# A change to a kernel

A Trainium2 kernel in Tile for eight cores. Each change is traced through the code before it is run; then its result is given, and at the end why.

## The inputs

From the reference program:

~~~python
kernel_name = 'mk_conv_attn_hybrid_d2_conv_nchw512_r4_565495'
~~~

The reference program's inputs, by name, type and shape, before any split over the cores:

~~~text
x: bfloat16 [8, 128, 16, 16]
L0_conv_wq: bfloat16 [64, 128]
L0_conv_bq: bfloat16 [64]
L0_conv_wk: bfloat16 [64, 128]
L0_conv_bk: bfloat16 [64]
L0_conv_wv: bfloat16 [128, 128]
L0_conv_wkm: bfloat16 [1, 128]
L0_conv_bkm: bfloat16 [1]
L0_conv_gamma: bfloat16 [1]
L1_attn_q_w: bfloat16 [128, 128]
L1_attn_q_b: bfloat16 [128]
L1_attn_k_w: bfloat16 [128, 128]
L1_attn_k_b: bfloat16 [128]
L1_attn_v_w: bfloat16 [128, 128]
L1_attn_v_b: bfloat16 [128]
L1_attn_out_w: bfloat16 [128, 128]
L1_attn_out_b: bfloat16 [128]
L1_ffn_router_w: bfloat16 [128, 8]
L1_ffn_w1: bfloat16 [8, 128, 256]
L1_ffn_w2: bfloat16 [8, 256, 128]
L1_ffn_w3: bfloat16 [8, 128, 256]
~~~

## The kernel

This version passes the check below. Lines that stand in the diff are not repeated here, as marked.

~~~python
import math
from concourse import bass, mybir
from concourse.libnrt import (
    PhysicalAddress,
    get_dma_mask_from_physical,
    logical_to_physical_core_id,
)
BF = mybir.dt.bfloat16
F32 = mybir.dt.float32
ALU = mybir.AluOpType
ACT = mybir.ActivationFunctionType
AX = mybir.AxisListType
def input_shard_spec():
    return {}
def kernel(tc, ins, outs):
# ... lines 16 to 45 stand in the diff
            ab[n] = load(nc.gpsimd, f"{n}_b", [128, 1], ins[f"L1_attn_{n}_b"].rearrange("(p o) -> p o", o=1))
        ob = load(nc.gpsimd, "out_b", [1, 128], ins["L1_attn_out_b"].rearrange("(o p) -> o p", o=1))
        rw = load(nc.gpsimd, "rw", [128, 8], ins["L1_ffn_router_w"][:, :])
# ... lines 49 to 287 stand in the diff
~~~

## The check

Each version is built for the chip and then run in the instruction-level simulator with its race detector on. The run must end, and the outputs must be finite and agree with the reference within bounds. A version can fail by a data race, a semaphore race, a deadlock, NaN or inf, wrong values, a read of memory that it has not written, or a refusal by the build. The simulator fills memory that was never written with NaN and refuses most reads of bytes that still belong to an earlier tile. Tile gives a tile its slot at its first write; tiles of one tag take their slots in the order in which the code first writes them, while other ready work may be reordered; a deadlock over slots is found when the kernel is built.

## Change 1, to the kernel above

~~~diff
--- before.py
+++ after.py
@@ -16,30 +16,39 @@
     nc = tc.nc
     out = outs[0]
     x = ins["x"].rearrange("b c h w -> c b (h w)")
-    pid = nc.vector.partition_id()
     with (
         tc.tile_pool(name="const", bufs=1) as cp,
         tc.tile_pool(name="work", bufs=1) as wp,
-        tc.tile_pool(name="psum", bufs=8, space=bass.MemoryType.PSUM) as pp,
+        tc.tile_pool(name="psc", bufs=4, space=bass.MemoryType.PSUM) as pc,
+        tc.tile_pool(name="psm", bufs=3, space=bass.MemoryType.PSUM) as pm,
+        tc.tile_pool(name="psy", bufs=1, space=bass.MemoryType.PSUM) as py,
     ):
-        def bank(dt=F32):
-            n = 512 if dt == F32 else 1024
-            return pp.tile([128, n], dt, tag="ps", name="ps")
+        def cbank(dt=F32):
+            return pc.tile([128, 512 if dt == F32 else 1024], dt, tag="c", name="c")
+        def mbank():
+            return pm.tile([128, 512], F32, tag="m", name="m")
+        def wt(shape, dt, name):
+            return wp.tile(shape, dt, name=name)
         def load(eng, name, shape, src, dt=BF):
             t = cp.tile(shape, dt, name=name)
             eng.dma_start(out=t[:], in_=src)
             return t
+        pid = nc.vector.partition_id()
+        nc.scalar.preload_act_table_set("natural_log_exp_and_others")
+        xh = [cp.tile([128, 4, 256], BF, name=f"xh{i}") for i in range(2)]
         wq = load(nc.sync, "wq", [64, 128], ins["L0_conv_wq"][:, :])
-        xall = cp.tile([128, 8, 256], BF, name="xall")
-        nc.scalar.dma_start(out=xall[:, 0:4, :], in_=x[:, 0:4, :])
-        nc.sync.dma_start(out=xall[:, 4:8, :], in_=x[:, 4:8, :])
-        wk = load(nc.gpsimd, "wk", [64, 128], ins["L0_conv_wk"][:, :])
+        wk = load(nc.scalar, "wk", [64, 128], ins["L0_conv_wk"][:, :])
+        nc.gpsimd.dma_start(out=xh[0][:], in_=x[:, 0:4, :])
+        nc.sync.dma_start(out=xh[1][:], in_=x[:, 4:8, :])
+        bq = load(nc.scalar, "bq", [64, 1], ins["L0_conv_bq"].rearrange("(p o) -> p o", o=1))
+        wkm = load(nc.scalar, "wkm", [128, 1], ins["L0_conv_wkm"].rearrange("o c -> c o"))
         wv = load(nc.sync, "wv", [128, 128], ins["L0_conv_wv"][:, :])
-        bq = load(nc.gpsimd, "bq", [64, 1], ins["L0_conv_bq"].rearrange("(p o) -> p o", o=1))
-        wkm = load(nc.gpsimd, "wkm", [128, 1], ins["L0_conv_wkm"].rearrange("o c -> c o"))
-        gam = load(nc.gpsimd, "gam", [128, 1], ins["L0_conv_gamma"][:].partition_broadcast(128))
-        aw = {}
-        ab = {}
+        gam = load(nc.sync, "gam", [128, 1], ins["L0_conv_gamma"][:].partition_broadcast(128))
+        ident = cp.tile([128, 128], BF, name="ident")
+        nc.vector.memset(ident[:], 1.0)
+        nc.gpsimd.affine_select(out=ident[:], in_=ident[:], compare_op=ALU.is_equal, fill=0.0,
+                                base=0, pattern=[[-1, 128]], channel_multiplier=1)
+        aw, ab = {}, {}
         for n in ("q", "k", "v", "out"):
             aw[n] = load(nc.sync, f"{n}_w", [128, 128], ins[f"L1_attn_{n}_w"][:, :])
         for n in ("q", "k", "v"):
@@ -49,239 +58,308 @@
         w1 = load(nc.sync, "w1", [128, 8, 256], ins["L1_ffn_w1"].rearrange("e d f -> d e f"))
         w3 = load(nc.sync, "w3", [128, 8, 256], ins["L1_ffn_w3"].rearrange("e d f -> d e f"))
         w2 = load(nc.sync, "w2", [128, 8, 2, 128], ins["L1_ffn_w2"].rearrange("e (p j) d -> p e j d", j=2))
-        ident = cp.tile([128, 128], BF, name="ident")
-        nc.gpsimd.memset(ident[:], 1.0)
-        nc.gpsimd.affine_select(out=ident[:], in_=ident[:], compare_op=ALU.is_equal, fill=0.0,
-                                base=0, pattern=[[-1, 128]], channel_multiplier=1)
-        identh = cp.tile([128, 128], BF, name="identh")
-        nc.vector.tensor_scalar_mul(identh[:], ident[:], 0.5)
-        identf = cp.tile([128, 128], F32, name="identf")
-        nc.vector.tensor_copy(identf[:], ident[:])
-        blk = cp.tile([128, 128], BF, name="blk")
-        nc.gpsimd.memset(blk[:], 1.0)
-        nc.gpsimd.affine_select(out=blk[:].rearrange("p (h d) -> p h d", d=16), in_=blk[:].rearrange("p (h d) -> p h d", d=16),
-                                compare_op=ALU.is_ge, fill=0.0, base=0, pattern=[[-16, 8], [0, 16]], channel_multiplier=1)
-        nc.gpsimd.affine_select(out=blk[:].rearrange("p (h d) -> p h d", d=16), in_=blk[:].rearrange("p (h d) -> p h d", d=16),
-                                compare_op=ALU.is_ge, fill=0.0, base=15, pattern=[[16, 8], [0, 16]], channel_multiplier=-1)
-        wd = cp.tile([128, 8, 128], BF, name="wd")
-        for d in range(8):
-            nc.gpsimd.tensor_scalar(wd[:, d, :], blk[:], math.cos(math.pi / 16 * d), 1.0, ALU.mult, ALU.mult)
-        ones = cp.tile([1, 128], BF, name="ones")
-        nc.vector.memset(ones[:], 1.0)
-        eps5 = cp.tile([128, 1], F32, name="eps5")
-        nc.vector.memset(eps5[:], 1e-5)
-        every = cp.tile([128, 8, 256], BF, name="every")
-        nc.gpsimd.memset(every[:], 0.0)
-        mt_ps = bank()
-        nc.tensor.matmul(mt_ps[:, 0:128], lhsT=wq[:], rhs=wk[:], start=True, stop=True)
-        nc.tensor.matmul(mt_ps[:, 128:129], lhsT=wk[:], rhs=bq[:], start=True, stop=True)
-        mt = cp.tile([128, 128], BF, name="mt")
-        nc.vector.tensor_scalar_mul(mt[:], mt_ps[:, 0:128], 0.125)
-        u = cp.tile([128, 1], F32, name="u")
-        nc.vector.scalar_tensor_tensor(u[:], mt_ps[:, 128:129], 0.125, wkm[:], ALU.mult, ALU.add)
-        wt_ps = bank(BF)
-        gamf = cp.tile([128, 1], F32, name="gamf")
-        nc.vector.tensor_copy(gamf[:], gam[:])
-        nc.tensor.transpose(wt_ps[:, 0:128], wv[:], ident[:])
-        wvT = cp.tile([128, 128], BF, name="wvT")
-        nc.vector.tensor_scalar_mul(wvT[:], wt_ps[:, 0:128], gamf[:])
-        wt2_ps = bank(BF)
-        awT = cp.tile([128, 4, 128], BF, name="awT")
-        for i, n in enumerate(("q", "k", "v", "out")):
-            nc.tensor.transpose(wt2_ps[:, i * 128:(i + 1) * 128], aw[n][:], ident[:])
-        nc.scalar.copy(awT[:].rearrange("p a b -> p (a b)"), wt2_ps[:, 0:512])
-        abf = cp.tile([128, 3], F32, name="abf")
-        for i, n in enumerate(("q", "k", "v")):
-            nc.vector.tensor_copy(abf[:, i:i + 1], ab[n][:])
-        xown = wp.tile([128, 8, 32], BF, name="xown")
-        nc.vector.tensor_copy(xown[:, 0:4, :], xall[:, 0:4, bass.ds(pid * 32, 32)])
-        nc.vector.tensor_copy(xown[:, 4:8, :], xall[:, 4:8, bass.ds(pid * 32, 32)])
-        xo = xown[:].rearrange("p b m -> p (b m)")
-        g_ps = bank()
-        nc.tensor.matmul(g_ps[:, 0:256], lhsT=mt[:], rhs=xo, start=True, stop=True)
-        g = wp.tile([128, 256], BF, name="g")
-        nc.vector.tensor_scalar_add(g[:], g_ps[:, 0:256], u[:])
-        sim = bank()
-        for b in range(8):
-            g2, j = divmod(b, 4)
-            nc.tensor.matmul(sim[32 * j:32 * j + 32, g2 * 256:(g2 + 1) * 256],
-                             lhsT=g[:, b * 32:(b + 1) * 32], rhs=xall[:, b, :], start=True, stop=True)
-        nmax = wp.tile([128, 2], F32, name="nmax")
-        nc.vector.tensor_reduce(nmax[:], sim[:].rearrange("p (g n) -> p g n", g=2), axis=AX.X, op=ALU.max, negate=True)
-        P = wp.tile([128, 2, 256], BF, name="P")
-        ssum = wp.tile([128, 2], F32, name="ssum")
-        for g2 in range(2):
-            nc.scalar.activation(P[:, g2, :], sim[:, g2 * 256:(g2 + 1) * 256], ACT.Exp, bias=nmax[:, g2:g2 + 1],
-                                 accum_out=ssum[:, g2:g2 + 1])
-        rs = wp.tile([128, 2], F32, name="rs")
-        nc.vector.reciprocal(rs[:], ssum[:])
-        vT = wp.tile([128, 8, 2, 128], BF, name="vT")
-        for q4 in range(4):
-            v_ps = bank()
-            for i in range(4):
-                b, h = divmod(q4 * 4 + i, 2)
-                nc.tensor.matmul(v_ps[:, i * 128:(i + 1) * 128], lhsT=xall[:, b, h * 128:(h + 1) * 128],
-                                 rhs=wvT[:], start=True, stop=True)
-            dst = vT[:, 2 * q4:2 * q4 + 2, :, :].rearrange("p a h o -> p (a h o)")
-            if q4 % 2:
-                nc.vector.tensor_copy(dst, v_ps[:])
-            else:
-                nc.scalar.copy(dst, v_ps[:])
-        xT_ps = bank(BF)
-        for g2 in range(2):
-            nc.tensor.transpose(xT_ps[:, g2 * 128:(g2 + 1) * 128], xo[:, g2 * 128:(g2 + 1) * 128], ident[:])
-        xT = wp.tile([128, 2, 128], BF, name="xT")
-        nc.vector.tensor_copy(xT[:].rearrange("p a b -> p (a b)"), xT_ps[:, 0:256])
-        PT = wp.tile([128, 4, 128], BF, name="PT")
-        pt_ps = bank(BF)
-        for i in range(4):
-            g2, h = divmod(i, 2)
-            nc.tensor.transpose(pt_ps[:, i * 128:(i + 1) * 128], P[:, g2, h * 128:(h + 1) * 128], ident[:])
-        nc.vector.tensor_copy(PT[:, 0:2, :].rearrange("p a b -> p (a b)"), pt_ps[:, 0:256])
-        nc.vector.tensor_copy(PT[:, 2:4, :].rearrange("p a b -> p (a b)"), pt_ps[:, 256:512])
-        x1 = wp.tile([128, 2, 128], F32, name="x1")
-        for g2 in range(2):
-            av = bank()
-            for j in range(4):
-                b = 4 * g2 + j
-                for h in range(2):
-                    nc.tensor.matmul(av[32 * j:32 * j + 32, 0:128], lhsT=PT[:, 2 * g2 + h, 32 * j:32 * j + 32],
-                                     rhs=vT[:, b, h, :], start=(h == 0), stop=(h == 1))
-            nc.vector.scalar_tensor_tensor(x1[:, g2, :], av[:, 0:128], rs[:, g2:g2 + 1], xT[:, g2, :], ALU.mult, ALU.add)
-        def layernorm(src, tag):
-            st = wp.tile([128, 2, 6], F32, name=f"st{tag}")
-            mv = wp.tile([128, 2, 2], F32, name=f"mv{tag}")
-            for g2 in range(2):
-                nc.vector.bn_stats(st[:, g2, :], src[:, g2, :])
-                nc.vector.bn_aggr(mv[:, g2, :], st[:, g2, :])
-            ln = wp.tile([128, 2], F32, name=f"ln{tag}")
-            rstd = wp.tile([128, 2], F32, name=f"rstd{tag}")
-            nc.scalar.activation(ln[:], mv[:, :, 1], ACT.Ln, bias=eps5[:])
-            nc.scalar.activation(rstd[:], ln[:], ACT.Exp, scale=-0.5)
-            xn = wp.tile([128, 2, 128], BF, name=f"xn{tag}")
-            for g2 in range(2):
-                nc.vector.tensor_scalar(xn[:, g2, :], src[:, g2, :], mv[:, g2, 0:1], rstd[:, g2:g2 + 1],
-                                        ALU.subtract, ALU.mult)
-            t_ps = bank(BF)
-            for g2 in range(2):
-                nc.tensor.transpose(t_ps[:, g2 * 128:(g2 + 1) * 128], xn[:, g2, :], ident[:])
-            xnT = wp.tile([128, 256], BF, name=f"xnT{tag}")
-            nc.vector.tensor_copy(xnT[:], t_ps[:, 0:256])
-            return xnT
-        lnT = layernorm(x1, "a")
-        qkv = {}
-        for i, n in enumerate(("k", "q", "v")):
-            wi = ("q", "k", "v").index(n)
-            ps = bank()
-            nc.tensor.matmul(ps[:, 0:256], lhsT=awT[:, wi, :], rhs=lnT[:], start=True, stop=True)
-            t = wp.tile([128, 256], BF, name=f"t_{n}")
-            if n == "q":
-                nc.vector.tensor_scalar(t[:], ps[:, 0:256], abf[:, wi:wi + 1], 0.0, ALU.add, ALU.max)
-            elif n == "k":
-                nc.scalar.activation(t[:], ps[:, 0:256], ACT.Relu, bias=abf[:, wi:wi + 1])
-            else:
-                nc.scalar.activation(t[:], ps[:, 0:256], ACT.Identity, bias=abf[:, wi:wi + 1])
-            qkv[n] = t
-        offs = [0, 256, 512, 704, 864, 1024, 1120, 1184]
-        prod = wp.tile([128, 1280], BF, name="prod")
-        den = bank()
-        num = bank()
-        T = wp.tile([128, 1280], BF, name="T")
-        sb = [bank(), bank(), bank()]
-        for d in range(8):
-            L = 256 - 32 * d
-            o = offs[d]
-            nc.vector.tensor_tensor(prod[:, o:o + L], qkv["q"][:, 32 * d:], qkv["k"][:, 0:L], ALU.mult)
-        for d in range(8):
-            L = 256 - 32 * d
-            o = offs[d]
-            bk, so = divmod(o, 512)
-            nc.tensor.matmul(sb[bk][:, so:so + L], lhsT=wd[:, d, :], rhs=prod[:, o:o + L], start=True, stop=True)
-            nc.tensor.matmul(den[:, 32 * d:256], lhsT=wd[:, d, :], rhs=prod[:, o:o + L], start=(d == 0), stop=(d == 7))
-            nc.vector.tensor_tensor(T[:, o:o + L], sb[bk][:, so:so + L], qkv["v"][:, 0:L], ALU.mult)
-        for d in range(8):
-            L = 256 - 32 * d
-            o = offs[d]
-            nc.tensor.matmul(num[:, 32 * d:256], lhsT=ident[:], rhs=T[:, o:o + L], start=(d == 0), stop=(d == 7))
-        denc = wp.tile([128, 256], F32, name="denc")
-        nc.vector.tensor_scalar_max(denc[:], den[:, 0:256], 1e-6)
-        rden = wp.tile([128, 256], F32, name="rden")
-        nc.vector.reciprocal(rden[:], denc[:])
-        att = wp.tile([128, 256], BF, name="att")
-        nc.vector.tensor_tensor(att[:], num[:, 0:256], rden[:], ALU.mult)
-        ao = bank()
-        for g2 in range(2):
-            nc.tensor.matmul(ao[:, g2 * 128:(g2 + 1) * 128], lhsT=att[:, g2 * 128:(g2 + 1) * 128], rhs=awT[:, 3, :],
-                             start=True, stop=False)
-            nc.tensor.matmul(ao[:, g2 * 128:(g2 + 1) * 128], lhsT=ones[:], rhs=ob[:], start=False, stop=True)
-        x2 = wp.tile([128, 2, 128], F32, name="x2")
-        nc.vector.tensor_tensor(x2[:].rearrange("p a b -> p (a b)"), ao[:, 0:256], x1[:].rearrange("p a b -> p (a b)"), ALU.add)
-        x2T = layernorm(x2, "b")
-        lg = bank()
-        for g2 in range(2):
-            nc.tensor.matmul(lg[:, g2 * 8:(g2 + 1) * 8], lhsT=x2T[:, g2 * 128:(g2 + 1) * 128], rhs=rw[:], start=True, stop=True)
-        m8 = wp.tile([128, 2, 8], F32, name="m8")
-        nb = wp.tile([128, 2], F32, name="nb")
-        th = wp.tile([128, 2, 8], F32, name="th")
-        mk = wp.tile([128, 2, 8], F32, name="mk")
-        for g2 in range(2):
-            nc.vector.max(m8[:, g2, :], lg[:, g2 * 8:(g2 + 1) * 8])
-        nc.vector.tensor_scalar(nb[:], m8[:, :, 0], -0.5, None, ALU.mult)
-        nc.vector.scalar_tensor_tensor(nb[:], m8[:, :, 1], -0.5, nb[:], ALU.mult, ALU.add)
-        for g2 in range(2):
-            nc.scalar.activation(th[:, g2, :], lg[:, g2 * 8:(g2 + 1) * 8], ACT.Tanh, bias=nb[:, g2:g2 + 1])
-            nc.vector.tensor_scalar(mk[:, g2, :], lg[:, g2 * 8:(g2 + 1) * 8], m8[:, g2, 1:2], None, ALU.is_ge)
-        cmb = wp.tile([128, 2, 8], BF, name="cmb")
-        nc.vector.scalar_tensor_tensor(cmb[:].rearrange("p a b -> p (a b)"), th[:].rearrange("p a b -> p (a b)"), 1.0,
-                                       mk[:].rearrange("p a b -> p (a b)"), ALU.add, ALU.mult)
-        x2s = wp.tile([128, 8, 256], BF, name="x2s")
-        for ep in range(4):
-            cb = bank()
-            for i in range(2):
-                for g2 in range(2):
-                    e = ep * 2 + i
-                    nc.tensor.matmul(cb[:, i * 256 + g2 * 128:i * 256 + (g2 + 1) * 128],
-                                     lhsT=cmb[:, g2, e:e + 1].to_broadcast([128, 128]), rhs=identh[:], start=True, stop=True)
-            for i in range(2):
-                nc.vector.tensor_tensor(x2s[:, ep * 2 + i, :], cb[:, i * 256:(i + 1) * 256], x2T[:], ALU.mult)
-        y = bank()
-        sg = wp.tile([128, 8, 512], BF, name="sg")
-        h = wp.tile([128, 8, 2, 256], BF, name="h")
-        for e in range(8):
-            gp = bank()
-            for j in range(2):
-                nc.tensor.matmul(gp[:, j * 256:(j + 1) * 256], lhsT=w1[:, e, j::2], rhs=x2T[:], start=True, stop=True)
-            nc.scalar.activation(sg[:, e, :], gp[:], ACT.Silu)
-            up = bank()
-            for j in range(2):
-                nc.tensor.matmul(up[:, j * 256:(j + 1) * 256], lhsT=w3[:, e, j::2], rhs=x2s[:, e, :], start=True, stop=True)
-            nc.vector.tensor_tensor(h[:, e, :, :].rearrange("p a b -> p (a b)"), up[:], sg[:, e, :], ALU.mult)
-            for j in range(2):
-                nc.tensor.matmul(y[:, 0:256], lhsT=w2[:, e, j, :], rhs=h[:, e, j, :],
-                                 start=(e == 0 and j == 0), stop=(e == 7 and j == 1))
-            if e == 0:
-                for g2 in range(2):
-                    nc.tensor.matmul(y[:, g2 * 128:(g2 + 1) * 128], lhsT=x2[:, g2, :], rhs=identf[:], start=False, stop=False)
-        nc.vector.tensor_copy(every[:, 0, :], y[:, 0:256])
-        fin = wp.tile([128, 8, 256], BF, name="fin")
-        with tc.collective(replica_groups=[list(range(8))], shared_outs=[every[:]], sems=1) as cc:
-            (recv,) = cc.sems
-            for arm in tc.SwitchCoreId([mybir.EngineType.Pool]):
-                rank = arm.logical % 8
-                base = arm.logical - rank
-                def phys(r):
-                    return logical_to_physical_core_id(base + r, arm.node_id_4)
-                if rank == 0:
-                    cc.wait_entry_barrier(synchronizes=[every[:]])
-                    n = sum(bin(get_dma_mask_from_physical(phys(r), phys(0))).count("1") for r in range(1, 8))
-                    cc.wait_inc(recv, n, acquire=[every[:]])
+        every = [cp.tile([128, 8, 128], BF, name=f"every{i}") for i in range(2)]
+        for i in range(2):
+            nc.vector.memset(every[i][:], 0.0)
+        with tc.collective(replica_groups=[list(range(8))], shared_outs=[every[0][:], every[1][:]], sems=2) as cc:
+            blk = cp.tile([128, 128], BF, name="blk")
+            nc.vector.memset(blk[:], 1.0)
+            b3 = blk[:].rearrange("p (h d) -> p h d", d=16)
+            nc.gpsimd.affine_select(out=b3, in_=b3, compare_op=ALU.is_ge, fill=0.0, base=0,
+                                    pattern=[[-16, 8], [0, 16]], channel_multiplier=1)
+            nc.gpsimd.affine_select(out=b3, in_=b3, compare_op=ALU.is_ge, fill=0.0, base=15,
+                                    pattern=[[16, 8], [0, 16]], channel_multiplier=-1)
+            wd = cp.tile([128, 8, 128], BF, name="wd")
+            for d in range(8):
+                nc.gpsimd.tensor_scalar(wd[:, d, :], blk[:], math.cos(math.pi / 16 * d), 1.0, ALU.mult, ALU.mult)
+            identh = cp.tile([128, 128], BF, name="identh")
+            nc.gpsimd.tensor_scalar(identh[:], ident[:], 0.5, 1.0, ALU.mult, ALU.mult)
+            identf = cp.tile([128, 128], F32, name="identf")
+            nc.gpsimd.tensor_copy(identf[:], ident[:])
+            ones = cp.tile([1, 128], BF, name="ones")
+            nc.vector.memset(ones[:], 1.0)
+            eps5 = cp.tile([128, 1], F32, name="eps5")
+            nc.vector.memset(eps5[:], 1e-5)
+            mhalf = cp.tile([128, 1], F32, name="mhalf")
+            nc.vector.memset(mhalf[:], -0.5)
+            kpad = cp.tile([128, 352], BF, name="kpad")
+            vpad = cp.tile([128, 352], BF, name="vpad")
+            nc.vector.memset(kpad[:, 0:96], 0.0)
+            nc.vector.memset(vpad[:, 0:96], 0.0)
+            mt_ps = cbank()
+            nc.tensor.matmul(mt_ps[:, 0:128], lhsT=wq[:], rhs=wk[:], start=True, stop=True)
+            nc.tensor.matmul(mt_ps[:, 128:129], lhsT=wk[:], rhs=bq[:], start=True, stop=True)
+            mt = cp.tile([128, 128], BF, name="mt")
+            nc.vector.tensor_scalar_mul(mt[:], mt_ps[:, 0:128], 0.125)
+            u = cp.tile([128, 1], F32, name="u")
+            nc.vector.scalar_tensor_tensor(u[:], mt_ps[:, 128:129], 0.125, wkm[:], ALU.mult, ALU.add)
+            gamf = cp.tile([128, 1], F32, name="gamf")
+            nc.vector.tensor_copy(gamf[:], gam[:])
+            wvT = cp.tile([128, 128], BF, name="wvT")
+            awT = cp.tile([128, 4, 128], BF, name="awT")
+            abf = cp.tile([128, 3], F32, name="abf")
+            rwf = cp.tile([128, 8], F32, name="rwf")
+            def prep_wv():
+                ps = cbank(BF)
+                nc.tensor.transpose(ps[:, 0:128], wv[:], ident[:])
+                nc.vector.tensor_scalar_mul(wvT[:], ps[:, 0:128], gamf[:])
+            def prep_attn():
+                ps = cbank(BF)
+                for i, n in enumerate(("q", "k", "v", "out")):
+                    nc.tensor.transpose(ps[:, i * 128:(i + 1) * 128], aw[n][:], ident[:])
+                nc.scalar.copy(awT[:].rearrange("p a b -> p (a b)"), ps[:, 0:512])
+                for i, n in enumerate(("q", "k", "v")):
+                    nc.gpsimd.tensor_copy(abf[:, i:i + 1], ab[n][:])
+                nc.gpsimd.tensor_copy(rwf[:], rw[:])
+            def rstd_act(var, tag):
+                ln = wt([128, 1], F32, f"ln{tag}")
+                r = wt([128, 1], F32, f"rstd{tag}")
+                nc.scalar.activation(ln[:], var, ACT.Ln, bias=eps5[:])
+                nc.scalar.activation(r[:], ln[:], ACT.Exp, scale=-0.5)
+                return r
+            def rstd_pool(var, tag):
+                ve = wt([128, 1], F32, f"ve{tag}")
+                r = wt([128, 1], F32, f"rstd{tag}")
+                nc.vector.tensor_scalar_add(ve[:], var, 1e-5)
+                nc.gpsimd.tensor_tensor(r[:], ve[:], mhalf[:], ALU.pow)
+                return r
+            def stats(src, tag):
+                st = wt([128, 6], F32, f"st{tag}")
+                mv = wt([128, 2], F32, f"mv{tag}")
+                nc.vector.bn_stats(st[:], src)
+                nc.vector.bn_aggr(mv[:], st[:])
+                return mv
+            X1, X2, X2T, CMB = {}, {}, {}, {}
+            def l0(h):
+                xs = xh[h]
+                xo = wt([128, 4, 32], BF, f"xo{h}")
+                nc.vector.tensor_copy(xo[:], xs[:, :, bass.ds(pid * 32, 32)])
+                xof = xo[:].rearrange("p b m -> p (b m)")
+                g_ps = cbank()
+                nc.tensor.matmul(g_ps[:, 0:128], lhsT=mt[:], rhs=xof, start=True, stop=True)
+                g = wt([128, 128], BF, f"g{h}")
+                nc.vector.tensor_scalar_add(g[:], g_ps[:, 0:128], u[:])
+                sim = cbank()
+                for j in range(4):
+                    nc.tensor.matmul(sim[32 * j:32 * j + 32, 0:256], lhsT=g[:, j * 32:(j + 1) * 32], rhs=xs[:, j, :],
+                                     start=True, stop=True)
+                nmax = wt([128, 1], F32, f"nmax{h}")
+                nc.vector.tensor_reduce(nmax[:], sim[:, 0:256], axis=AX.X, op=ALU.max, negate=True)
+                P = wt([128, 256], BF, f"P{h}")
+                ssum = wt([128, 1], F32, f"ssum{h}")
+                nc.scalar.activation(P[:], sim[:, 0:256], ACT.Exp, bias=nmax[:], accum_out=ssum[:])
+                rs = wt([128, 1], F32, f"rs{h}")
+                nc.vector.reciprocal(rs[:], ssum[:])
+                if h == 0:
+                    prep_wv()
+                vT = wt([128, 4, 2, 128], BF, f"vT{h}")
+                for p in range(2):
+                    v_ps = cbank()
+                    for i in range(4):
+                        j, hh = divmod(p * 4 + i, 2)
+                        nc.tensor.matmul(v_ps[:, i * 128:(i + 1) * 128], lhsT=xs[:, j, hh * 128:(hh + 1) * 128],
+                                         rhs=wvT[:], start=True, stop=True)
+                    dst = vT[:, 2 * p:2 * p + 2, :, :].rearrange("p a h o -> p (a h o)")
+                    if p:
+                        nc.vector.tensor_copy(dst, v_ps[:])
+                    else:
+                        nc.scalar.copy(dst, v_ps[:])
+                xT_ps = cbank(BF)
+                nc.tensor.transpose(xT_ps[:, 0:128], xof, ident[:])
+                xT = wt([128, 128], BF, f"xT{h}")
+                nc.scalar.copy(xT[:], xT_ps[:, 0:128])
+                pt_ps = cbank(BF)
+                for i in range(2):
+                    nc.tensor.transpose(pt_ps[:, i * 128:(i + 1) * 128], P[:, i * 128:(i + 1) * 128], ident[:])
+                PT = wt([128, 2, 128], BF, f"PT{h}")
+                nc.vector.tensor_copy(PT[:].rearrange("p a b -> p (a b)"), pt_ps[:, 0:256])
+                av = cbank()
+                for j in range(4):
+                    for i in range(2):
+                        nc.tensor.matmul(av[32 * j:32 * j + 32, 0:128], lhsT=PT[:, i, 32 * j:32 * j + 32],
+                                         rhs=vT[:, j, i, :], start=(i == 0), stop=(i == 1))
+                x1 = wt([128, 128], F32, f"x1{h}")
+                nc.vector.scalar_tensor_tensor(x1[:], av[:, 0:128], rs[:], xT[:], ALU.mult, ALU.add)
+                X1[h] = x1
+            def attn(h):
+                x1 = X1[h]
+                mv = stats(x1[:], f"a{h}")
+                r = rstd_act(mv[:, 1:2], f"a{h}")
+                xn = wt([128, 128], BF, f"xn{h}")
+                nc.vector.tensor_scalar(xn[:], x1[:], mv[:, 0:1], r[:], ALU.subtract, ALU.mult)
+                t_ps = cbank(BF)
+                nc.tensor.transpose(t_ps[:, 0:128], xn[:], ident[:])
+                lT = wt([128, 128], BF, f"lT{h}")
+                nc.vector.tensor_copy(lT[:], t_ps[:, 0:128])
+                if h == 0:
+                    prep_attn()
+                o = 96 + 128 * h
+                q = wt([128, 128], BF, f"q{h}")
+                ps = cbank()
+                for i in range(3):
+                    nc.tensor.matmul(ps[:, i * 128:(i + 1) * 128], lhsT=awT[:, i, :], rhs=lT[:], start=True, stop=True)
+                nc.vector.tensor_scalar(q[:], ps[:, 0:128], abf[:, 0:1], 0.0, ALU.add, ALU.max)
+                nc.scalar.activation(kpad[:, o:o + 128], ps[:, 128:256], ACT.Relu, bias=abf[:, 1:2])
+                nc.scalar.activation(vpad[:, o:o + 128], ps[:, 256:384], ACT.Identity, bias=abf[:, 2:3])
+                nd = 4 if h == 0 else 8
+                def win(t, r0, n):
+                    a = t[:, 32 * r0:32 * r0 + 128]
+                    return bass.AP(a.tensor, a.offset, [a.ap[0], [32, n], [1, 128]])
+                prod = wt([128, nd, 128], BF, f"prod{h}")
+                T = wt([128, nd, 128], BF, f"T{h}")
+                qb = q[:].unsqueeze(1).to_broadcast([128, 4, 128])
+                for r0 in range(0, nd, 4):
+                    nc.vector.tensor_tensor(prod[:, r0:r0 + 4, :], qb, win(kpad, r0, 4), ALU.mult)
+                small = cbank()
+                for r in range(nd):
+                    d = nd - 1 - r
+                    nc.tensor.matmul(small[:, 0:8], lhsT=prod[:, r, :], rhs=wd[:, d, ::16], start=(r == 0), stop=(r == nd - 1))
+                rd = wt([128, 8], F32, f"rd{h}")
+                nc.vector.tensor_scalar_max(rd[:], small[:, 0:8], 1e-6)
+                nc.vector.reciprocal(rd[:], rd[:])
+                rx = wt([128, 128], F32, f"rx{h}")
+                nc.gpsimd.tensor_copy(rx[:].rearrange("p (a b) -> p a b", b=16),
+                                      rd[:].unsqueeze(2).to_broadcast([128, 8, 16]))
+                rb_ps = cbank()
+                nc.tensor.matmul(rb_ps[:, 0:128], lhsT=rx[:], rhs=identf[:],
+                                 start=True, stop=True)
+                rb = wt([128, 128], F32, f"rb{h}")
+                nc.scalar.copy(rb[:], rb_ps[:, 0:128])
+                for r0 in range(0, nd, 4):
+                    s_ps = cbank()
+                    for i in range(4):
+                        nc.tensor.matmul(s_ps[:, i * 128:(i + 1) * 128], lhsT=wd[:, nd - 1 - r0 - i, :], rhs=prod[:, r0 + i, :],
+                                         start=True, stop=True)
+                    nc.vector.tensor_tensor(T[:, r0:r0 + 4, :], s_ps[:].rearrange("p (a b) -> p a b", b=128), win(vpad, r0, 4),
+                                            ALU.mult)
+                num = cbank()
+                for r in range(nd):
+                    nc.tensor.matmul(num[:, 0:128], lhsT=ident[:], rhs=T[:, r, :], start=(r == 0), stop=(r == nd - 1))
+                att = wt([128, 128], BF, f"att{h}")
+                nc.vector.tensor_tensor(att[:], num[:, 0:128], rb[:], ALU.mult)
+                ao = cbank()
+                nc.tensor.matmul(ao[:, 0:128], lhsT=ones[:], rhs=ob[:], start=True, stop=False)
+                nc.tensor.matmul(ao[:, 0:128], lhsT=att[:], rhs=awT[:, 3, :], start=False, stop=True)
+                x2 = wt([128, 128], F32, f"x2{h}")
+                nc.vector.tensor_tensor(x2[:], ao[:, 0:128], x1[:], ALU.add)
+                X2[h] = x2
+            def router(h):
+                x2 = X2[h]
+                mv = stats(x2[:], f"b{h}")
+                r = rstd_act(mv[:, 1:2], f"b{h}") if h == 0 else rstd_pool(mv[:, 1:2], f"b{h}")
+                xn = wt([128, 128], F32, f"yn{h}")
+                nc.vector.tensor_scalar(xn[:], x2[:], mv[:, 0:1], r[:], ALU.subtract, ALU.mult)
+                t_ps = cbank()
+                nc.tensor.transpose(t_ps[:, 0:128], xn[:], identf[:])
+                x2T = wt([128, 128], BF, f"x2T{h}")
+                nc.vector.tensor_copy(x2T[:], t_ps[:, 0:128])
+                x2Tf = wt([128, 128], F32, f"x2Tf{h}")
+                nc.vector.tensor_copy(x2Tf[:], t_ps[:, 0:128])
+                X2T[h] = x2T
+                lg = cbank()
+                nc.tensor.matmul(lg[:, 0:8], lhsT=x2Tf[:], rhs=rwf[:], start=True, stop=True)
+                m8 = wt([128, 8], F32, f"m8{h}")
+                nc.vector.max(m8[:], lg[:, 0:8])
+                nb = wt([128, 1], F32, f"nb{h}")
+                nc.vector.tensor_scalar(nb[:], m8[:, 0:1], m8[:, 1:2], -0.5, ALU.add, ALU.mult)
+                th = wt([128, 8], F32, f"th{h}")
+                nc.scalar.activation(th[:], lg[:, 0:8], ACT.Tanh, bias=nb[:])
+                mk = wt([128, 8], F32, f"mk{h}")
+                nc.vector.tensor_scalar(mk[:], lg[:, 0:8], m8[:, 1:2], None, ALU.is_ge)
+                cmb = wt([128, 8], BF, f"cmb{h}")
+                nc.vector.scalar_tensor_tensor(cmb[:], th[:], 1.0, mk[:], ALU.add, ALU.mult)
+                CMB[h] = cmb
+            Y, XS, MINE = {}, {}, {}
+            def combine(h, half):
+                if half == 0:
+                    XS[h] = wt([128, 8, 128], BF, f"xs{h}")
+                cb = mbank()
+                for i in range(4):
+                    e = half * 4 + i
+                    nc.tensor.matmul(cb[:, i * 128:(i + 1) * 128], lhsT=CMB[h][:, e:e + 1].to_broadcast([128, 128]),
+                                     rhs=identh[:], start=True, stop=True)
+                x2b = X2T[h][:].unsqueeze(1).to_broadcast([128, 4, 128])
+                dst = XS[h][:, half * 4:half * 4 + 4, :]
+                if half == 0:
+                    nc.vector.tensor_tensor(dst, cb[:].rearrange("p (a b) -> p a b", b=128), x2b, ALU.mult)
                 else:
-                    pa = PhysicalAddress.from_phys(phys(0), node_id=arm.node_id_4)
-                    cc.remote_dma(every[:, rank, :], every[:, 0, :], remote_sem=recv, pid=pa.pnc, routing_id=pa.rid,
-                                  dma_engine_mask=get_dma_mask_from_physical(arm.pa.phys, pa.phys))
-        ev = every[:].rearrange("p r (b m) -> p b r m", b=8)
-        nc.vector.tensor_copy(fin[:, 0:4, :].rearrange("p b (r m) -> p b r m", r=8), ev[:, 0:4])
-        nc.vector.tensor_copy(fin[:, 4:8, :].rearrange("p b (r m) -> p b r m", r=8), ev[:, 4:8])
-        o = out.rearrange("b c h w -> c b (h w)")
-        nc.sync.dma_start(out=o[:, 0:4, :], in_=fin[:, 0:4, :])
-        nc.scalar.dma_start(out=o[:, 4:8, :], in_=fin[:, 4:8, :])
+                    cs = wt([128, 4, 128], BF, f"cs{h}")
+                    nc.scalar.copy(cs[:].rearrange("p a b -> p (a b)"), cb[:])
+                    nc.gpsimd.tensor_tensor(dst, cs[:], x2b, ALU.mult)
+            def moe_pair(h, p):
+                if p == 0:
+                    Y[h] = py.tile([128, 512], F32, tag="y", name="y")
+                y = Y[h]
+                gp = mbank()
+                for i in range(2):
+                    for j in range(2):
+                        nc.tensor.matmul(gp[:, (2 * i + j) * 128:(2 * i + j + 1) * 128], lhsT=w1[:, 2 * p + i, j::2],
+                                         rhs=X2T[h][:], start=True, stop=True)
+                sg = wt([128, 512], BF, f"sg{h}{p}")
+                nc.scalar.activation(sg[:], gp[:], ACT.Silu)
+                if p in (0, 1):
+                    combine(h, p)
+                up = mbank()
+                for i in range(2):
+                    for j in range(2):
+                        nc.tensor.matmul(up[:, (2 * i + j) * 128:(2 * i + j + 1) * 128], lhsT=w3[:, 2 * p + i, j::2],
+                                         rhs=XS[h][:, 2 * p + i, :], start=True, stop=True)
+                hb = wt([128, 512], BF, f"hb{h}{p}")
+                nc.vector.tensor_tensor(hb[:], up[:], sg[:], ALU.mult)
+                if p == 0:
+                    nc.tensor.matmul(y[:, 0:128], lhsT=X2[h][:], rhs=identf[:], start=True, stop=False)
+                for i in range(2):
+                    for j in range(2):
+                        nc.tensor.matmul(y[:, 0:128], lhsT=w2[:, 2 * p + i, j, :],
+                                         rhs=hb[:, (2 * i + j) * 128:(2 * i + j + 1) * 128],
+                                         start=False, stop=(p == 3 and i == 1 and j == 1))
+            def finish(h):
+                MINE[h] = wt([128, 128], BF, f"mine{h}")
+                nc.vector.tensor_copy(MINE[h][:], Y[h][:, 0:128])
+            def gather(h):
+                recv = cc.sems[h]
+                for arm in tc.SwitchCoreId([mybir.EngineType.Pool]):
+                    rank = arm.logical % 8
+                    base = arm.logical - rank
+                    def phys(r):
+                        return logical_to_physical_core_id(base + r, arm.node_id_4)
+                    if rank == 0:
+                        cc.wait_entry_barrier(synchronizes=[every[h][:]])
+                        n = sum(bin(get_dma_mask_from_physical(phys(r), phys(0))).count("1") for r in range(1, 8))
+                        cc.wait_inc(recv, n, acquire=[every[h][:]])
+                    else:
+                        pa = PhysicalAddress.from_phys(phys(0), node_id=arm.node_id_4)
+                        cc.remote_dma(every[h][:, rank, :], MINE[h][:], remote_sem=recv, pid=pa.pnc, routing_id=pa.rid,
+                                      dma_engine_mask=get_dma_mask_from_physical(arm.pa.phys, pa.phys))
+            od = out.rearrange("b c h w -> c b (h w)")
+            def store(h, engs):
+                fin = wt([128, 4, 256], BF, f"fin{h}")
+                f4 = fin[:].rearrange("p b (r m) -> p b r m", r=8)
+                nc.gpsimd.tensor_copy(f4[:, :, 0, :], MINE[h][:].rearrange("p (b m) -> p b m", b=4))
+                ev = every[h][:].rearrange("p r (b m) -> p b r m", b=4)
+                n = len(engs)
+                for i, (ce, de) in enumerate(engs):
+                    sl = slice(i * 4 // n, (i + 1) * 4 // n)
+                    for b in range(sl.start, sl.stop):
+                        cpf = ce.copy if ce is nc.scalar else ce.tensor_copy
+                        cpf(f4[:, b, 1:8, :], ev[:, b, 1:8, :])
+                    de.dma_start(out=od[:, 4 * h + sl.start:4 * h + sl.stop, :], in_=fin[:, sl, :])
+            l0(0)
+            attn(0)
+            router(0)
+            nc.scalar.preload_act_table_set("silu_and_others")
+            l0(1)
+            attn(1)
+            router(1)
+            for p in range(4):
+                moe_pair(0, p)
+            finish(0)
+            moe_pair(1, 0)
+            moe_pair(1, 1)
+            gather(0)
+            store(0, [(nc.gpsimd, nc.sync)])
+            moe_pair(1, 2)
+            moe_pair(1, 3)
+            finish(1)
+            gather(1)
+            store(1, [(nc.vector, nc.sync), (nc.scalar, nc.scalar)])
~~~

### Trace

1. Hunks in order.
 - Hunk 1, pools: one 8-bank tag becomes `c` (4), `m` (3) and `y` (1). `xall` splits into `xh[0]` and `xh[1]`, and loads move between queues. The `ident` memset moves to DVE, and ACT table preloads appear.
 - Hunk 2, first part: `every` becomes two [128, 8, 128] tiles. The collective opens early with `sems=2`, and the constants and weight preparation sit inside it.
 - Hunk 2, second part: L0, attention and router run per half (128 columns). Attention uses `kpad`/`vpad` with hand-built windows.
 - Hunk 2, third part: the MoE runs in expert pairs, with one gather and one store per half.

2. PSUM space. 4 + 3 + 1 = 8 banks, and each tile is 512 fp32 or 1024 bf16, which is 2 KiB. It fits exactly. SBUF holds w1, w3 and w2 at 4 KiB per partition each, and the other tiles are 2 KiB or less, so no total comes near the limit.

3. Tags in the bufs=1 pool. Could two tiles share a name and block each other? The passing `load` makes every tile through one variable `t` with `name=name` and keeps them all live, so the name separates them. In the new code every `wt` name carries h, and the pair tiles carry h and p (`sg00`..`sg13`). `xn{h}` is in attention and `yn{h}` in the router; the `ln`/`rstd` tags are a0, a1, b0. `cs{h}` is made only for half 1. There is no collision.

4. Slot order for `c`. In `l0(0)` the first writes are g_ps, sim, the `prep_wv` bank, v_ps, v_ps, xT_ps, pt_ps, av. The fifth can take g_ps's slot, which `tensor_scalar_add(g...)` releases before sim needs g. Does any holder need a later bank? sim is read by nmax and Exp, neither of which needs a later bank. In `attn(1)` the order is t_ps, ps, small, rb_ps, s_ps, s_ps, num, ao; each reader uses earlier results only. num waits on T, whose s_ps banks precede it. No cycle forms.

5. Slots for `m` and `y`. Pair 0 writes gp, cb, up in three slots; the next gp waits until gp's Silu or cb's reader has finished. Half 1's `Y` is first written after `finish(0)` in code, and `tensor_copy(MINE[h][:], Y[h][:, 0:128])` is the last reader of the old tile. That chain contains nothing from half 1.

6. Windows. `[a.ap[0], [32, n], [1, 128]]` starts at 32·r0. For h=0, nd=4: r=0 covers columns 0..127, r=3 covers 96..223. Queries sit at 96..223, so r=3 is d=0 and r=0 is d=3, as `d = nd - 1 - r` says. For h=1: r=4 starts at 128 (d=3), and r=7 covers 224..351, inside 352. Columns 0..95 are zeroed by `memset(kpad[:, 0:96], 0.0)` and its `vpad` twin; 96..223 come from `attn(0)`, 224..351 from `attn(1)`. No unwritten byte is read. Omitted d of 4..7 in half 0 would touch no earlier token, matching the old `prod` ranges. Later steps remain inside the partition row, as the Trainium skill's "SBUF — State Buffer" page requires.

7. Denominator. `lhsT=prod[:, r, :]` is [channels, tokens], and `wd[:, d, ::16]` picks one column per head, so `small` is [tokens, 8]. After max and reciprocal, Pool expands SBUF `rd` to [128, 128], and fp32 `rx` against `identf` gives [channels, tokens]. The copy `rb` is in SBUF, so `att` has one PSUM input. Accumulation starts at r=0 and stops at nd-1, with one group in the bank.

8. Operand legality. T reads s_ps and vpad, x2 reads ao and x1, hb reads up and sg: one PSUM tensor each, as the skill's "PSUM — Partial Sum Buffer" page demands. Pool reads `cs`, a ScalarE copy of cb, not cb itself. The fp32 transpose uses fp32 PSUM and `identf`. `ALU.pow` on Pool takes two SBUF fp32 tensors; the Trainium skill does not say whether that op is offered there. Variance plus 1e-5 is positive, so the power is finite.

9. Router and mixture. nb = -(m1+m2)/2, so tanh takes ±(m1-m2)/2 at the top two; adding 1, masking and halving through `identh` gives the two-way softmax. Logits now use fp32 `x2Tf`, closer to a reference than bf16. Half 0 of `combine` fills experts 0..3 before pair 0's up, half 1 fills 4..7 at p=1 before pairs 2 and 3. Pair 3 uses experts 6 and 7, and `stop` falls on the last matmul. The residual opens the y group with `start=True`, once.

10. Tables. Could `silu_and_others` leave a later Exp or Ln in the wrong set? The skill's "ScalarE: Activation LUTs" page says a back-end pass places a load before each activation that needs one; the old code relied on that with no preload. This costs time, provided the builder tracks the preload.

11. Gather. `recv = cc.sems[h]`: each half has its own semaphore, so increments of half 1 cannot meet the wait of half 0. Rank 0 waits for n mask bits summed over ranks 1..7, the same mask each sender uses. Senders write row `rank` from `MINE[h]`, a separate tile per half and never overwritten.

12. Stores. `ev[:, b, 1:8, :]` reads only remote rows; row 0 comes from `MINE`. `acquire=[every[h][:]]` orders those reads although the collective is still open. On other ranks the rows hold zeros from the memset. Is the second `wait_entry_barrier` harmful? It follows the first on Pool; printed lines do not show that it consumes anything. Pool's wait at `gather(0)` blocks only Pool work placed behind it, and a sender's half-0 result depends on no rank-0 half-1 work, so no cross-core cycle appears.

13. Remaining reads. `xh`, `rwf`, `abf` and `awT` are written before use: `prep_wv` precedes v_ps, and `prep_attn` precedes the q/k/v matmuls and the router. `fin` has r=0 and r=1..7 filled for all four b before each DMA slice.

14. Weighing. No certain fault was found. The riskiest new access is the read of `every[h]` inside the open collective, closed by `cc.wait_inc(recv, n, acquire=[every[h][:]])`. Residual doubt lies in the repeated entry wait, Pool `pow` and the hand-built AP. The forecast is a pass.

Verdict before the run: it passes the check (chance of passing: 66 in 100).

### Result

The version passed the check.

## Why change 1 passed

A near version produced NaN or inf:

~~~text
concourse.bass_interp.WorkerFailure: Worker process crashed during simulation: 1 (exit code 1), 2 (exit code 1), 3 (exit code 1), 4 (exit code 1), 5 (exit code 1), 6 (exit code 1), 7 (exit code 1), 8 (exit code 1)
Worker 1 raised bass_rust.NonfiniteError: rd0_296 has 16 nonfinite elements, 0.09765625%
(The other workers' errors are in this exception's `raised`, and on stderr.)
~~~

From that version to this one:

~~~diff
--- before.py
+++ after.py
@@ -216,8 +216,9 @@
                     nc.tensor.matmul(small[:, 0:8], lhsT=prod[:, r, :], rhs=wd[:, d, ::16], start=(r == 0), stop=(r == nd - 1))
                 rd = wt([128, 8], F32, f"rd{h}")
-                nc.vector.reciprocal(rd[:], small[:, 0:8])
+                nc.vector.tensor_scalar_max(rd[:], small[:, 0:8], 1e-6)
+                nc.vector.reciprocal(rd[:], rd[:])
                 rx = wt([128, 128], F32, f"rx{h}")
-                nc.vector.tensor_scalar_min(rx[:].rearrange("p (a b) -> p a b", b=16),
-                                            rd[:].unsqueeze(2).to_broadcast([128, 8, 16]), 1e6)
+                nc.gpsimd.tensor_copy(rx[:].rearrange("p (a b) -> p a b", b=16),
+                                      rd[:].unsqueeze(2).to_broadcast([128, 8, 16]))
                 rb_ps = cbank()
                 nc.tensor.matmul(rb_ps[:, 0:128], lhsT=rx[:], rhs=identf[:],
~~~

The near version broke at the per-head denominator. `q` and `kpad` are clipped at zero (`ALU.max` with 0.0, `ACT.Relu`), and the first 96 pad columns are zeros, so every product in `prod` can be zero for a token and head. `small[:, 0:8]` is then exactly zero. The near version ran `nc.vector.reciprocal(rd[:], small[:, 0:8])` first and bounded the result one instruction later, with a minimum of 1e6 into `rx`. The message names `rd0_296` with 16 nonfinite elements. Its 0.09765625% is 16 of 16384, the size of the broadcast [128, 8, 16] view that the minimum reads; this fits one entry of the 1024 in `rd`, counted 16 times. That tile is the unbounded reciprocal of half 0. The message does not print the operand, but it is a sum of nonnegative products with positive weights, made by the same lines in the version that passed, so the entry was zero or too small to invert.

This version writes `tensor_scalar_max(rd[:], small[:, 0:8], 1e-6)` before `reciprocal(rd[:], rd[:])`, so no entry exceeds about 1e6. The numerator is zero there too, hence `att` is finite. The old kernel had the same order: `denc` clamped, then `rden`. The deciding rule comes from the message: an intermediate inf fails the check when a later line reads it, even if that line would bound it. The same lines also move the expansion to Pool, reading SBUF `rd`; nothing in the message concerns that.

Gathering is ordered separately: `cc.wait_inc(recv, n, acquire=[every[h][:]])` makes rank 0's later reads wait.

The trace in hindsight. Step 7 walked the deciding lines, "After max and reciprocal", but never asked whether `small` can be zero, so the near version's risk went unstated.

Step 3 is incomplete in "The `ln`/`rstd` tags are a0, a1, b0": `rstd_pool` also makes an `rstd` tile under b1. The name is still unique, so its conclusion stands.

Step 12 is false in "Pool's wait at `gather(0)` blocks only Pool work placed behind it", as far as `wait_inc` goes: by default it executes nothing and holds no engine; later accesses to `every[0]` wait, here the Pool copies in `store(0)`.

Step 13 is false in "filled for all four b before each DMA slice": in `store(1)` the first DMA follows b = 0 and 1 only, which is all it reads.

The pass settles, in the simulator, the doubts over Pool `pow`, the hand-built window and the repeated entry wait. On a chip: not run.

To carry over. When a change rewrites a normalisation whose denominator sums clipped products, check that the clamp is applied before the reciprocal, because this check refuses an intermediate inf even where a later minimum would remove it.
